# A change to a kernel

A Trainium2 kernel in raw Bass. Each change is traced through the code before it is run; then its result is given, and at the end why.

## The inputs

From the reference program:

~~~python
kernel_name = 'mk_recurrent_d2_jaxref_r8_05c400'
~~~

The reference program's inputs, by name, type and shape:

~~~text
L0_attn_X: float32 [4, 1024, 128]
L0_attn_W_qkv: float32 [128, 3072]
L0_attn_W_out: float32 [1024, 128]
L0_ffn_router_w: float32 [8, 128]
L0_ffn_w_fc: float32 [8, 512, 128]
L0_ffn_w_proj: float32 [8, 128, 512]
L0_ffn_shared_fc: float32 [512, 128]
L0_ffn_shared_proj: float32 [128, 512]
L1_attn_dt: float32 [64]
L1_attn_A: float32 [64]
L1_attn_Bmat: float32 [128, 64]
L1_attn_C: float32 [64, 128]
L1_attn_D: float32 [128]
L1_attn_norm_w: float32 [128]
L1_ffn_w_gate: float32 [352, 128]
L1_ffn_w_up: float32 [352, 128]
L1_ffn_w_down: float32 [128, 352]
~~~

## The kernel

This version passes the check below. Parts that the changes do not touch are left out, as marked.

~~~python
import concourse.bass as bass
from concourse import mybir
from contextlib import ExitStack
F32 = mybir.dt.float32
F32R = mybir.dt.float32r
U32 = mybir.dt.uint32
ALU = mybir.AluOpType
ACT = mybir.ActivationFunctionType
AX = mybir.AxisListType
B, T, D = 4, 1024, 128
NT = B * T
P = 128
TILES = NT // P
TPB = T // P
CH = 512
NCH = NT // CH
H, DH = 16, 64
PAIRS = H // 2
RING = 8
ADD0 = 8
E, FF = 8, 512
ROUTED = 2 * NT // CH + E - 1
ROW = D + 1
FT = FF // P
S = 64
INNER = 352
# ... lines 27 to 30 left out
def attention_early(nc, ctx, g):
    sb, pb, sem = g.scope(ctx)
    g.qkv = sb("qkv_raw", [P, PAIRS, 3, 2 * DH], F32)
    g.wout = sb("wout_raw", [P, PAIRS, D], F32)
    g.w_hi = sb("w_hi", [P, 2, 2 * DH], F32R)
    g.w_lo = sb("w_lo", [P, 2, 2 * DH], F32R)
# ... lines 37 to 55 left out
def layer0_norm_and_router(nc, ctx, g):
    sb, pb, sem = g.scope(ctx)
# ... lines 58 to 76 left out
    before = sb("before", [P, P], F32)
# ... lines 78 to 96 left out
    x_in = [sem(f"x_in{b}") for b in range(B)]
# ... lines 98 to 104 left out
    xt_ready = sem("xt_ready")
    hi_done = sem("hi_done")
    lo_done = sem("lo_done")
# ... lines 108 to 115 left out
    def tiles(b):
        return slice(b * TPB, (b + 1) * TPB)
    def cols(b):
        return slice(b * T, (b + 1) * T)
    with nc.Block() as block:
        @block.sync
        def _(sp):
# ... lines 123 to 133 left out
            rows, blank_rows = (t.rearrange("(k p n) d -> k p (n d)", k=4, p=P) for t in (g.rows, g.inp["blank_d"]))
# ... lines 135 to 138 left out
        def _(pool):
# ... lines 140 to 155 left out
            pool.sem_inc(g.add_done, ADD0 - 1)
# ... lines 157 to 160 left out
        def _(act):
            for b in range(B):
                act.wait_ge(xt_ready, b + 1)
                nc.scalar.activation(g.xh[:, cols(b)], ps_t[b % 2][:, :], ACT.Copy).then_inc(hi_done, 1)
# ... lines 165 to 168 left out
            nc.scalar.activation(g.w_hi[:, :, :], g.qkv[:, 0, 0:2, :], ACT.Copy).then_inc(g.w_staged, 1)
            act.wait_ge(gap_done, B)
            nc.scalar.activation(ratio[:, :], gap[:, :], ACT.Exp).then_inc(ratio_done, 1)
        @block.vector
        def _(v):
# ... lines 174 to 179 left out
            def moments(b):
                v.wait_ge(x_in[b], 16)
# ... lines 182 to 189 left out
                nc.vector.tensor_scalar(var_eps[:, b, :], mv[:, b, :, 1], LN_EPS, None, ALU.add).then_inc(var_done, 1)
# ... lines 191 to 196 left out
            def low(b):
                v.wait_ge(hi_done, b + 1)
                nc.vector.tensor_tensor(g.xl[:, cols(b)], ps_t[b % 2][:, :], g.xh[:, cols(b)].bitcast(F32), ALU.subtract).then_inc(lo_done, 1)
            def two_largest(b):
# ... lines 201 to 209 left out
                nc.vector.tensor_tensor(gap[:, r], top[:, r, 1], top[:, r, 0], ALU.subtract).then_inc(gap_done, 1)
# ... lines 211 to 217 left out
                nc.vector.tensor_tensor(picks[:, r, :], pick[0][:, r, :], pick[1][:, r, :], ALU.add).then_inc(picks_done, 1)
# ... lines 219 to 222 left out
            nc.vector.tensor_tensor(rw_lo[:, :], rw_raw[:, :], rw_hi[:, :].bitcast(F32), ALU.subtract).then_inc(rw_done, 1)
# ... lines 224 to 269 left out
        def _(pe):
            def transposed(b):
                pe.wait_ge(xn_done, b + 1)
                if b >= 2:
                    pe.wait_ge(lo_done, b - 1)
                for t in range(TPB):
                    ins = nc.tensor.transpose(ps_t[b % 2][:, t * P:(t + 1) * P], x_tok[:, b * TPB + t, :], g.ident[:, :])
                ins.then_inc(xt_ready, 1)
            def router(b):
                pe.wait_ge(lo_done, b + 1)
                if b >= 2:
                    pe.wait_ge(lg_done, b - 1)
                for t in range(TPB):
                    tok = slice(b * T + t * P, b * T + (t + 1) * P)
                    out = ps_lg[b % 2][:, t * E:(t + 1) * E]
                    nc.tensor.matmul(out, g.xh[:, tok], rw_hi[:, :], start=True, stop=False)
                    nc.tensor.matmul(out, g.xh[:, tok], rw_lo[:, :], start=False, stop=False)
                    ins = nc.tensor.matmul(out, g.xl[:, tok], rw_hi[:, :], start=False, stop=True)
                ins.then_inc(lg_ready, 1)
            pe.wait_ge(consts_in, 7 * 16)
            pe.wait_ge(rw_done, 2)
            transposed(0)
            transposed(1)
            router(0)
            transposed(2)
            router(1)
            transposed(3)
            router(2)
            router(3)
            pe.wait_ge(picks_done, B)
            pe.wait_ge(mh_done, 2)
# ... lines 301 to 506 stand in the diff
                nc.scalar.activation(r[:, q % NZ, :], ps_z[q % NZ][:, :], ACT.Relu).then_inc(relu_done, 1)
            def high(i, q):
                act.wait_ge(sq_done, NZ + i * NB + q + 1)
# ... lines 510 to 654 stand in the diff
    KT = T // P
    STEPS = 2 * KT
    VISITS = STEPS // 2
    SCALE = DH ** -0.5
    QW = 2 * FF * E // N
    QUARTERS = 2 * FF // QW
    EARLY = 3
    PARTS = 4
    ADDS = KT - 1
    P0 = 2
    PRESETS = 6
    HEADS = [slice(x * DH, (x + 1) * DH) for x in range(2)]
    qkv, wout, w_hi, w_lo, wv_hi, wv_lo, wo = g.qkv, g.wout, g.w_hi, g.w_lo, g.wv_hi, g.wv_lo, g.wo
    probs, psum_k, mask, ones, ones_r, mxw, V = g.probs, g.psum_k, g.mask, g.ones, g.ones_r, g.mxw, g.V
    w_in, preset, w_staged, wlo_staged, add_done = g.attn_w_in, g.preset, g.w_staged, g.wlo_staged, g.add_done
    k_hi, k_lo, q_hi, q_lo = ([sb(f"{name}{p}", [P, T], F32R) for p in range(2)] for name in ("k_hi", "k_lo", "q_hi", "q_lo"))
    shift = [sb(f"shift{h}", [P, CH], F32R) for h in range(2)]
    V_next = sb("V_next", [P, TPB, 4 * DH], F32)
    xs_hi = sb("xs_hi", [P, T], F32R)
    xs_lo = sb("xs_lo", [P, T], F32R)
# ... lines 675 to 681 left out
    we = sb("we_raw", [P, QW], F32)
# ... lines 683 to 688 left out
    ps_x = pb("ps_x", [P, CH])
# ... lines 690 to 698 left out
    hi_done = sem("qk_hi_done")
# ... lines 700 to 716 left out
    LAST = ["out0", "den1", "out1"]
# ... lines 718 to 720 left out
    READ = {"a": xa_done, "v": xv_done}
# ... lines 722 to 744 left out
    def chunk(name):
# ... lines 746 to 750 left out
    with nc.Block() as block:
        @block.sync
        def _(sp):
            def move(p):
                sp.dma_start(V[p][:, :, :], V_next[:, :, p * 2 * DH:(p + 1) * 2 * DH]).then_inc(v_moved[p], 16)
            def expert_part(n):
                rows, col = bass.ds(n // QUARTERS * P, P), n % QUARTERS * QW
                sp.wait_ge(we_lo_done, n + 1)
                sp.dma_start(g.w_split[rows, bass.ds(col, QW)], we_hi[:, :].bitcast(F32)).then_inc(we_out, 16)
                sp.dma_start(g.w_split[rows, bass.ds(col + 2 * FF, QW)], we_lo[:, :].bitcast(F32)).then_inc(we_out, 16)
            def load_part(n):
                sp.dma_start(we[:, :], g.inp["experts_d"][bass.ds(n // QUARTERS * P, P), bass.ds(n % QUARTERS * QW, QW)]).then_inc(we_in, 16)
# ... lines 763 to 765 left out
            with sp.Fori(0, N // 2) as i:
# ... lines 767 to 770 left out
                sp.dma_start(xs_hi[:, :].bitcast(F32), g.xh[:, batch].bitcast(F32)).then_inc(xs_in, 16)
                sp.dma_start(xs_lo[:, :].bitcast(F32), g.xl[:, batch].bitcast(F32)).then_inc(xs_in, 16)
# ... lines 773 to 782 left out
        def _(pe):
            def bank_free(n, name):
                names = FIRST if n is None else LAST if n is N else LIST
                at = names.index(name)
# ... lines 787 to 791 left out
            def projection(n, name, b):
                bank_free(n, name)
                if name == "K0":
                    pe.wait_ge(w_staged, 1 if n is None else n + 2)
                    pe.wait_ge(wlo_staged, 1 if n is None else n + 2)
                c = "QKV".index(name[0])
                tok = bass.ds(b * T + int(name[1]) * CH, CH)
# ... lines 799 to 801 left out
            def v_rows(n, name, par):
                bank_free(n, name)
                two = int(name[1]) + (par * 2 if n is not None else 0)
                if n is None:
                    hi, lo, w = g.xh, g.xl, slice(0, 2)
                else:
                    hi, lo, w = xs_hi, xs_lo, bass.ds((n // 2 + 1) % (PAIRS // 2) * 2, 2)
                    if two == 0:
                        pe.wait_ge(xs_in, n // 2 * 32 + 32)
                for t in range(2):
                    tok = slice((two * 2 + t) * P, (two * 2 + t + 1) * P)
# ... lines 813 to 895 left out
            for n, par in pairs(pe):
                b = (n + 1) // PAIRS % B
                for t in range(STEPS):
                    p = t // 2
                    unit, i = maximum(t)
                    other = 1 - par if unit > 1 else par
# ... lines 902 to 936 left out
        def _(act):
            def stage(n, par):
# ... lines 939 to 942 left out
            def read(n, name, par):
# ... lines 944 to 948 left out
                elif name[0] == "V":
                    two = int(name[1]) + (0 if n is None else 2 - 2 * par)
                    rows = V_next[:, two * 2:two * 2 + 2, :].rearrange("p t d -> p (t d)")
# ... lines 952 to 1041 left out
            def low(n, name, par):
                hi, lo = (k_hi, k_lo) if name[0] == "K" else (q_hi, q_lo)
                v.wait_ge(hi_done, rounded(n, name))
                nc.vector.tensor_tensor(lo[par][:, chunk(name)], ps_x[:, :], hi[par][:, chunk(name)].bitcast(F32), ALU.subtract).then_inc(xv_done, 1)
# ... lines 1046 to 1154 left out
def layer1(nc, ctx, g):
    sb, pb, sem = g.scope(ctx)
# ... lines 1157 to 1160 left out
    HALF = T // CH
    LAST = NCH - 1
# ... lines 1163 to 1201 left out
    up = sb("up", [P, 2, INNER], F32)
# ... lines 1203 to 1212 left out
    ps_x = ps_a[:, 0:CH]
# ... lines 1214 to 1216 left out
    ps_o = ps_d[:, 0:CH]
    x_in = [sem(f"x1_in{b}") for b in range(B)]
    c_in = sem("l1_consts_in")
    w_in = sem("l1_weights_in")
# ... lines 1221 to 1234 left out
    y_ready = sem("y_ready")
    y_done = sem("y_done")
# ... lines 1237 to 1257 left out
    o_done = sem("o_done")
    stored = sem("stored")
    def rows(b):
        return slice(b * TPB, (b + 1) * TPB)
    def blocks(ap):
        return ap.rearrange("p (n k) -> p n k", k=BLK)
# ... lines 1264 to 1288 left out
    with nc.Block() as block:
# ... lines 1290 to 1354 left out
            def body(c):
                n = streams_before(c)
                if not first(c):
                    pool.wait_ge(hT_ready, c)
                for i, end in enumerate((A_END, 2 * QS if no_input(c) else B_END)):
                    pool.wait_ge(q_step, steps_before(c) + end)
                    scaled(hq[:, i * HT:(i + 1) * HT, :].rearrange("p t (n k) -> p (t n) k", k=BLK), q_h[i],
                           n + i).then_inc(hq_done, 1)
                    if i == 0 and not last(c):
                        hidden(c + 1, 0)
                        hidden(c + 1, 1)
                if not no_input(c):
                    quantised_input(c + 3, steps_before(c) + X_END, n + 2)
            chunks(body)(pool)
        @block.scalar
        def _(act):
# ... lines 1371 to 1374 left out
            def weights():
                act.wait_ge(wT_ready, 1)
                for k in range(2):
                    nc.scalar.activation(wT_gu[:, k * INNER:(k + 1) * INNER], ps_c[:, k * CH:k * CH + INNER], ACT.Copy)
                for j, (lo, n) in enumerate(IB):
                    ins = nc.scalar.activation(wT_dn[0:n, j, :], ps_d[0:n, j * P:(j + 1) * P], ACT.Copy)
                ins.then_inc(wT_done, 1)
# ... lines 1382 to 1404 left out
            def gate(c):
                act.wait_ge(dn_ready, c + 1)
                if not first(c):
                    act.wait_ge(pr2_done, c)
                nc.scalar.activation(g1[:, :], ps_x, ACT.Silu).then_inc(g1_done, 1)
# ... lines 1410 to 1435 left out
            def body(c):
                if not first(c):
                    gate(c - 1)
                if not no_hidden(c):
                    input_T(c + 2)
                if first(c):
                    recurrence(0)
                if not no_result(c):
                    finish(c - 2)
                act.wait_ge(hT_ready, c + 1)
                for j, (lo, n) in enumerate(IB):
                    ins = nc.scalar.activation(hqT[0:n, j, :], ps_h[j][0:n, :], ACT.Copy)
                ins.then_inc(hT_done, 1)
                if not no_hidden(c):
                    gate_up(c + 2)
                if first(c):
                    recurrence(1)
# ... lines 1453 to 1457 left out
        def _(v):
# ... lines 1459 to 1476 left out
            def moments(b):
# ... lines 1478 to 1482 left out
                gate = g.gate[:, b * T:(b + 1) * T]
# ... lines 1484 to 1528 left out
            def body(c):
                hA, hB = ((h[:, bass.ds(c % 2, 1), i * HT:(i + 1) * HT, :].rearrange("p a t (n k) -> p (a t n) k", k=BLK),
                           *(a[:] for a in q_h[i])) for i in range(2))
                v.wait_ge(h_done, c * TC + HT)
                if not first(c):
                    v.wait_ge(hq_done, 2 * c - 1)
                quantise(nc, v, q_step, steps_before(c), [hA])
                if not no_result(c):
                    gated(c - 2)
                v.wait_ge(h_done, c * TC + TC)
                if not first(c):
                    v.wait_ge(hq_done, 2 * c)
                if no_input(c):
                    quantise(nc, v, q_step, steps_before(c) + QS, [hB])
                else:
                    v.wait_ge(xq_done, c + 3)
                    quantise(nc, v, q_step, steps_before(c) + QS, [hB, (input_rows(c + 3), *(a[:] for a in q_x))])
                if first(c):
                    states_of(1)
# ... lines 1548 to 1560 left out
        def _(pe):
            def attended(b):
                if b >= 2:
                    pe.wait_ge(x1_done, b - 1)
                for t in range(TPB):
                    tok = slice(b * T + t * P, b * T + (t + 1) * P)
                    ins = nc.tensor.transpose((ps_a, ps_b)[b % 2][:, t * P:(t + 1) * P], g.sT[:, tok], g.ident[:, :])
                ins.then_inc(prT_ready, 1)
            def weights():
                pe.wait_ge(wq_done, 2)
                pe.wait_ge(ud_done, 1)
                for k in range(2):
                    for j, (lo, n) in enumerate(IB):
                        nc.tensor.transpose(ps_c[:, k * CH + lo:k * CH + lo + n], wq_gu[0:n, 3 * k + j, :], g.ident[0:n, 0:n])
                for j, (lo, n) in enumerate(IB):
                    ins = nc.tensor.transpose(ps_d[0:n, j * P:(j + 1) * P], wq_dn[:, lo:lo + n], g.ident[:, :])
                ins.then_inc(wT_ready, 1)
# ... lines 1578 to 1599 left out
            def gate_up(c):
                pe.wait_ge(xqT_done, c + 1)
                for t in range(TC):
                    if not first(c) or t >= 2:
                        pe.wait_ge(sg_done, c * TC + t - 1)
                    tok = slice(t * P, (t + 1) * P)
                    nc.tensor.matmul(ps_gate[t % 2], xqT[:, tok], wT_gu[:, 0:INNER], start=True, stop=True)
                    nc.tensor.matmul(ps_up[t % 2], xqT[:, tok], wT_gu[:, INNER:2 * INNER], start=True, stop=True).then_inc(gu_ready, 1)
            def token_rows(c):
                pe.wait_ge(pr2_done, c + 1)
                for t in range(TC):
                    o = ps_o[:, t * P:(t + 1) * P]
                    nc.tensor.matmul(o, pr2[:, t * P:(t + 1) * P], g.ident[:, :], start=True, stop=False)
                    ins = nc.tensor.matmul(o, g.ident[:, :], x1[:, bass.ds(c * TC + t, 1), :].rearrange("p a d -> p (a d)"), start=False, stop=True)
                ins.then_inc(o_ready, 1)
# ... lines 1615 to 1622 left out
            pe.wait_ge(x1_done, B)
# ... lines 1624 to 1629 left out
            def recurrence(half):
                for c in range(half * NCH // 2, (half + 1) * NCH // 2):
                    q, k = divmod(c, HALF)
                    pe.wait_ge(scan_done, q // 2 + 1)
                    if c >= 2:
                        pe.wait_ge(y_done, c - 1)
                    r = slice(q % 2 * S, (q % 2 + 1) * S)
                    nc.tensor.matmul(ps_h[c % 2], cmat[r, :], states[r, q // 2, k * CH:(k + 1) * CH], start=True, stop=True).then_inc(y_ready, 1)
            def body(c):
                if not first(c):
                    pe.wait_ge(g1_done, c)
                if not no_hidden(c):
                    input_T(c + 2)
                if first(c):
                    pe.wait_ge(ud_done, B)
                    recurrence(0)
                    pe.wait_ge(y_done, NCH // 2)
                elif no_result(c):
                    pe.wait_ge(y_done, NCH)
                else:
                    token_rows(c - 2)
                    pe.wait_ge(o_done, c - 1)
                pe.wait_ge(hq_done, 2 * c + 2)
                for j, (lo, n) in enumerate(IB):
                    for t in range(TC):
                        ins = nc.tensor.transpose(ps_h[j][0:n, t * P:(t + 1) * P], hq[:, t, lo:lo + n], g.ident[:, :])
                ins.then_inc(hT_ready, 1)
                if not no_hidden(c):
                    gate_up(c + 2)
                pe.wait_ge(hT_done, c + 1)
                for j, (lo, n) in enumerate(IB):
                    ins = nc.tensor.matmul(ps_x, wT_dn[0:n, j, :], hqT[0:n, j, :], start=j == 0, stop=j == 2)
                ins.then_inc(dn_ready, 1)
                if first(c):
                    recurrence(1)
            chunks(body)(pe)
            token_rows(LAST - 1)
            pe.wait_ge(o_done, LAST)
            token_rows(LAST)
class Shared:
    def __init__(self, nc):
        self.nc = nc
    def scope(self, ctx):
        nc = self.nc
        def sb(name, shape, dt):
            return ctx.enter_context(nc.sbuf_tensor(name, shape, dt))
        def pb(name, shape):
            return ctx.enter_context(nc.psum_tensor(name, shape, F32))
        def sem(name):
            return ctx.enter_context(nc.semaphore(name))
        return sb, pb, sem
def program(nc, args, out):
    g = Shared(nc)
    g.inp = args
    g.out = out
    g.rows = nc.dram_tensor("rows", (ROUTED * CH, ROW), F32, kind="Internal").ap()
    g.w_split = nc.dram_tensor("w_split", (E * P, 4 * FF), F32, kind="Internal").ap()
    g.results = nc.dram_tensor("results", (2 * NT + ROUTED * CH, D), F32, kind="Internal").ap()
    with ExitStack() as ctx:
        sb, pb, sem = g.scope(ctx)
        g.ident = sb("ident", [P, P], F32)
        g.x_tok = sb("x_tok", [P, NT], F32)
        g.gate = g.x_tok
        g.sT = sb("sT", [P, NT], F32)
        with ExitStack() as layer0:
            sb0, _, _ = g.scope(layer0)
            g.xh = sb0("xh", [P, NT], F32R)
            g.xl = sb0("xl", [P, NT], F32R)
            g.weight = sb0("weight", [P, 2, TILES], F32)
            g.pos = sb0("pos", [P, 2, TILES], U32)
            g.tile_w = sb0("tile_w", [P, ROUTED], U32)
            with ExitStack() as early:
                attention_early(nc, early, g)
                with ExitStack() as stage:
                    layer0_norm_and_router(nc, stage, g)
# ... lines 1705 to 1713 stand in the diff
    c = np.ascontiguousarray
    def both(fc, proj):
        n = fc.shape[0]
        up = fc.transpose(0, 2, 1)
        dn = proj.transpose(0, 2, 1).reshape(n, FT, P, D).transpose(0, 2, 1, 3).reshape(n, P, FF)
        return c(np.concatenate([up, dn], axis=2).reshape(n * P, 2 * FF))
    wq = a["L0_attn_W_qkv"].reshape(D, PAIRS, 2 * DH, 3)
    carry = np.ones((P, E, TILES), np.float32)
    carry[:, :, 0] = 0.0
    blank = np.zeros((ROUTED * CH, ROW), np.uint32)
    blank[:, D] = 2 * NT + np.arange(ROUTED * CH)
    mask = np.zeros((2, DH, 4), np.float32)
    for j in range(4):
        mask[:, j, j] = -1.0
    return {
        "X": c(a["L0_attn_X"]),
        "ident_d": np.eye(P, dtype=np.float32),
        "iota8_d": c(np.broadcast_to(np.arange(E, dtype=np.float32), (P, E))),
        "router_wT": c(a["L0_ffn_router_w"].T),
        "before_d": np.triu(np.ones((P, P), np.float32), 1),
        "carry_d": carry,
        "tile_no_d": c(np.broadcast_to(np.arange(ROUTED, dtype=np.float32), (P, ROUTED))),
# ... lines 1736 to 1759 left out
    for name, value in layouts(np, {k: np.asarray(v) for k, v in inputs.items()}).items():
# ... lines 1761 to 1766 left out
~~~

## The check

Each version is built for the chip and then run in the instruction-level simulator with its race detector on. The run must end, and the outputs must be finite and agree with the reference within bounds. A version can fail by a data race, a semaphore race, a deadlock, NaN or inf, wrong values, a read of memory that it has not written, or a refusal by the build. The simulator fills memory that was never written with NaN and refuses most reads of bytes that still belong to an earlier tile.

## Change 1, to the kernel above

~~~diff
--- before.py
+++ after.py
@@ -301,206 +301,199 @@
             ones_of = picks[:, :, :].rearrange("p t e -> p (t e)")
             nc.tensor.matmul(ps_n[0][:, :], before[:, :], ones_of, start=True, stop=True).then_inc(n_ready, 1)
             nc.tensor.matmul(ps_n[1][:, :], ones[:, :], ones_of, start=True, stop=True).then_inc(n_ready, 1)
-def expert_tiles(nc, ctx, g, routed):
+def expert_tiles(nc, ctx, g):
     sb, pb, sem = g.scope(ctx)
-    tag = "r_" if routed else "s_"
-    NTI = ROUTED if routed else NCH
     NS = 4
-    NI = -(-NTI // NS)
+    NTI = ROUTED + NCH
     NB = NS * FT
-    LAST = NI - 1
-    NTL = NTI - LAST * NS
-    NBL = NTL * FT
+    LOOP = (1, ROUTED // NS)
+    LAST = (NTI - 1) // NS
     LAG = 5
     SPLIT = 2
     NZ = 4
     NH = 8
     NO = 2
-    NW = NS if routed else 1
     NX = 2
-    r = sb(tag + "relu", [P, NZ, CH], F32)
-    r2 = sb(tag + "relu2", [P, NH, CH], F32)
-    h_hi = sb(tag + "h_hi", [P, NH, CH], F32R)
-    h_lo = sb(tag + "h_lo", [P, NH, CH], F32R)
-    if routed:
-        w = [sb(f"{tag}w{s}", [P, 4 * FF], F32R) for s in range(NS)]
-        w_hi = [t[:, 0:2 * FF] for t in w]
-        w_lo = [t[:, 2 * FF:4 * FF] for t in w]
-        w_row = [sb(f"{tag}w_row{s}", [P, 1], U32) for s in range(NS)]
-        x_raw = [sb(f"{tag}x_raw{s}", [P, CH // P, ROW], F32) for s in range(NS)]
-        x_hi = [sb(f"{tag}x_hi{s}", [P, CH], F32R) for s in range(NX)]
-        x_lo = [sb(f"{tag}x_lo{s}", [P, CH], F32R) for s in range(NX)]
-        oT = [sb(f"{tag}oT{s}", [P, CH], F32) for s in range(NO)]
-        y_row = [sb(f"{tag}y_row{s}", [P, CH // P, D], F32) for s in range(NS)]
-        y_at = [sb(f"{tag}y_at{s}", [P, CH // P, 1], U32) for s in range(NS)]
-    else:
-        w_raw = sb("s_w_raw", [P, 2 * FF], F32)
-        w_hi = [sb("s_w_hi", [P, 2 * FF], F32R)]
-        w_lo = [sb("s_w_lo", [P, 2 * FF], F32R)]
-        oT_all = sb("s_oT", [P, NT], F32)
-        y = [sb(f"y{k}", [P, TILES, D], F32) for k in range(2)]
-    ps_z = [pb(f"{tag}ps_z{i}", [P, CH]) for i in range(NZ)]
-    ps_o = [pb(f"{tag}ps_o{i}", [P, CH]) for i in range(NO)]
-    ps_2 = pb(tag + "ps_2", [P, 2 * CH])
-    ps_x, ps_y = ps_2[:, 0:CH], ps_2[:, CH:2 * CH]
-    w_in = [sem(f"{tag}w_in{s}") for s in range(NS if routed else 1)]
-    z_ready = sem(tag + "z_ready")
-    relu_done = sem(tag + "relu_done")
-    sq_done = sem(tag + "sq_done")
-    hi_done = sem(tag + "hi_done")
-    lo_done = sem(tag + "lo_done")
-    down_done = sem(tag + "down_done")
-    o_done = sem(tag + "o_done")
-    y_ready = sem(tag + "y_ready")
-    if routed:
-        x_in = [sem(f"x_in{s}") for s in range(NS)]
-        row_done = sem("row_done")
-        at_done = sem("at_done")
-        places_begun = sem("places_begun")
-        store_begun = sem("store_begun")
-        weights_begun = sem("weights_begun")
-        xt_ready = sem("xt_ready")
-        xhi_done = sem("xhi_done")
-        xlo_done = sem("xlo_done")
-        y_done = sem("y_done")
-        y_out = [sem(f"y_out{s}") for s in range(NS)]
-    else:
-        whi_done = sem("s_whi_done")
-        wlo_done = sem("s_wlo_done")
-        y_in = [[sem(f"y_in{b}{k}") for k in range(2)] for b in range(B)]
-        sum_step = sem("sum_step")
-        sum_done = sem("sum_done")
-        gate_done = sem("gate_done")
-    def is_int(i, value):
-        return isinstance(i, int) and i == value
+    NY = 2
+    r = sb("e_relu", [P, NZ, CH], F32)
+    r2 = sb("e_relu2", [P, NH, CH], F32)
+    h_hi = sb("e_h_hi", [P, NH, CH], F32R)
+    h_lo = sb("e_h_lo", [P, NH, CH], F32R)
+    w = [sb(f"e_ew{s}", [P, 4 * FF], F32R) for s in range(NS)]
+    ws_raw = sb("e_ws_raw", [P, 2 * FF], F32)
+    ws = sb("e_ws", [P, 4 * FF], F32R)
+    x_raw = [sb(f"e_x_raw{s}", [P, CH // P, ROW], F32) for s in range(NS)]
+    x_hi = [sb(f"e_x_hi{s}", [P, CH], F32R) for s in range(NX)]
+    x_lo = [sb(f"e_x_lo{s}", [P, CH], F32R) for s in range(NX)]
+    oT = [sb(f"e_oT{s}", [P, CH], F32) for s in range(NO)]
+    y_row = [sb(f"e_y_row{s}", [P, CH // P, D], F32) for s in range(NS)]
+    y_at = [sb(f"e_y_at{s}", [P, CH // P, 1], U32) for s in range(NS)]
+    y = [[sb(f"e_y{k}{s}", [P, CH // P, D], F32) for k in range(2)] for s in range(NY)]
+    ps_z = [pb(f"e_ps_z{i}", [P, CH]) for i in range(NZ)]
+    ps_o = [pb(f"e_ps_o{i}", [P, CH]) for i in range(NO)]
+    ps_x = pb("e_ps_x", [P, CH])
+    ps_y = pb("e_ps_y", [P, CH])
+    w_in = [sem(f"e_w_in{s}") for s in range(NS)]
+    ws_in = sem("e_ws_in")
+    wshi_done = sem("e_wshi_done")
+    wslo_done = sem("e_wslo_done")
+    x_in = [sem(f"e_x_in{s}") for s in range(NS)]
+    at_done = sem("e_at_done")
+    xt_ready = sem("e_xt_ready")
+    xhi_done = sem("e_xhi_done")
+    xlo_done = sem("e_xlo_done")
+    z_ready = sem("e_z_ready")
+    relu_done = sem("e_relu_done")
+    sq_done = sem("e_sq_done")
+    hi_done = sem("e_hi_done")
+    lo_done = sem("e_lo_done")
+    down_done = sem("e_down_done")
+    o_done = sem("e_o_done")
+    y_ready = sem("e_y_ready")
+    y_done = sem("e_y_done")
+    y_out = [sem(f"e_y_out{s}") for s in range(NS)]
+    store_begun = sem("e_store_begun")
+    y_in = [sem(f"e_y_in{s}") for s in range(NY)]
+    sum_done = sem("e_sum_done")
+    gate_done = sem("e_gate_done")
+    def at(i, s):
+        return i * NS + s
     def near(i, k, n):
-        if k < 0:
-            return None if is_int(i, 0) else (i - 1, k + n)
-        if is_int(i, LAST):
-            return (i, k) if k < n * NTL // NS else None
-        return (i, k) if k < n else (i + 1, k - n)
-    def blocks(i):
-        return range(NBL if is_int(i, LAST) else NB)
+        turn, k = divmod(k, n)
+        j = i + turn if turn else i
+        if isinstance(i, int) and not 0 <= j * n + k < NTI * n // NS:
+            return None
+        return j, k
     def tile(i, s):
         return near(i, s, NS)
     def blk(i, q):
         return near(i, q, NB)
+    def is_routed(i, s):
+        return not isinstance(i, int) or at(i, s) < ROUTED
+    def tiles(i):
+        return [s for s in range(NS) if not isinstance(i, int) or at(i, s) < NTI]
     def turns(eng, body):
         body(0)
-        if LAST > 1:
-            with eng.Fori(1, LAST) as i:
-                body(i)
-        body(LAST)
-    def batch_at(i, s):
-        t = i * NS + s
-        return t // 2 - 2 if t % 2 == 0 and t >= 4 else None
+        with eng.Fori(*LOOP) as i:
+            body(i)
+        for i in range(LOOP[1], LAST + 1):
+            body(i)
+    def tail(lag, n):
+        last = NTI * n // NS
+        return [divmod(k, n) for k in range(last - lag, last)]
+    def on_pool(i, s):
+        return isinstance(i, int) and at(i, s) >= ROUTED + 2
     with nc.Block() as block:
         @block.sync
         def _(sp):
-            if not routed:
-                sp.dma_start(w_raw[:, :], g.inp["shared_d"]).then_inc(w_in[0], 16)
-                for b in range(B):
-                    for k in range(2):
-                        first = k * NT + b * T
-                        sp.dma_start(y[k][:, b * TPB:(b + 1) * TPB, :],
-                                     g.results[first:first + T, :].rearrange("(n p) d -> p n d", p=P)).then_inc(y_in[b][k], 16)
-                return
-            def load(i, s):
-                sp.dma_start(x_raw[s][:, :, :], g.rows[bass.ds((i * NS + s) * CH, CH), :].rearrange("(n p) d -> p n d", p=P)).then_inc(x_in[s], 16)
-            def reload(i, s):
-                sp.wait_ge(xt_ready, (i - 1) * NS + s + 1)
-                sp.wait_ge(at_done, (i - 1) * NS + s + 1)
-                load(i, s)
+            def rows(i, s):
+                if not (isinstance(i, int) and i == 0):
+                    sp.wait_ge(xt_ready, at(i, s) - NS + 1)
+                    sp.wait_ge(at_done, at(i, s) - NS + 1)
+                sp.dma_start(x_raw[s][:, :, :], g.rows[bass.ds(at(i, s) * CH, CH), :].rearrange("(n p) d -> p n d", p=P)).then_inc(x_in[s], 16)
+            def weights(i, s):
+                first = sp.value_load(g.tile_w[0:1, bass.ds(at(i, s), 1)], min_val=0, max_val=(E - 1) * P)
+                if not (isinstance(i, int) and i == 0):
+                    sp.wait_ge(down_done, NH + (at(i, s) - NS + 1) * FT)
+                sp.dma_start(w[s][:, :].bitcast(F32), g.w_split[bass.ds(first, P), :]).then_inc(w_in[s], 16)
+            def sums(v):
+                s = v % NY
+                if v >= NY:
+                    sp.wait_ge(sum_done, v - NY + 1)
+                for k in range(2):
+                    sp.dma_start(y[s][k][:, :, :],
+                                 g.results[k * NT + v * CH:k * NT + (v + 1) * CH, :].rearrange("(n p) d -> p n d", p=P)).then_inc(y_in[s], 16)
+            rows(0, 0)
+            weights(0, 0)
+            rows(0, 1)
+            weights(0, 1)
+            sp.dma_start(ws_raw[:, :], g.inp["shared_d"]).then_inc(ws_in, 16)
+            for s in range(2, NS):
+                rows(0, s)
+                weights(0, s)
+            with sp.Fori(*LOOP) as i:
+                for s in range(NS):
+                    rows(i, s)
+                    weights(i, s)
+            for u in range(LOOP[1] * NS, ROUTED):
+                rows(*divmod(u, NS))
+                weights(*divmod(u, NS))
             for s in range(NS):
-                load(0, s)
-            with sp.Fori(1, LAST) as i:
-                for s in range(NS):
-                    reload(i, s)
-            for s in range(NTL):
-                reload(LAST, s)
+                sp.wait_ge(y_out[s], 64 * len(range(s, ROUTED, NS)))
+            for v in range(NCH):
+                sums(v)
         @block.tensor
         def _(pe):
             def tokens(i, s):
                 pe.wait_ge(x_in[s], i * 16 + 16)
-                if not (is_int(i, 0) and s == 0):
-                    pe.wait_ge(xlo_done, i * NS + s)
+                if not (isinstance(i, int) and at(i, s) == 0):
+                    pe.wait_ge(xlo_done, at(i, s))
                 for t in range(CH // P):
                     ins = nc.tensor.transpose(ps_x[:, t * P:(t + 1) * P], x_raw[s][:, t, 0:D], g.ident[:, :])
                 ins.then_inc(xt_ready, 1)
+            def weights_of(i, s):
+                return w[s] if is_routed(i, s) else ws
             def up(i, q):
                 s, j = divmod(q, FT)
                 if j == 0:
-                    if routed:
-                        pe.wait_ge(xlo_done, i * NS + s + 1)
+                    if is_routed(i, s):
+                        pe.wait_ge(xlo_done, at(i, s) + 1)
                         pe.wait_ge(w_in[s], i * 16 + 16)
-                    elif is_int(i, 0) and s == 0:
-                        pe.wait_ge(wlo_done, 1)
+                    else:
+                        pe.wait_ge(wslo_done, 1)
                 pe.wait_ge(relu_done, i * NB + q + 1)
-                w = slice(j * P, (j + 1) * P)
-                if routed:
+                hi, lo = slice(j * P, (j + 1) * P), slice(2 * FF + j * P, 2 * FF + (j + 1) * P)
+                if is_routed(i, s):
                     xh, xl = x_hi[s % NX][:, :], x_lo[s % NX][:, :]
                 else:
-                    chunk = bass.ds((i * NS + s) * CH, CH)
+                    chunk = slice((at(i, s) - ROUTED) * CH, (at(i, s) - ROUTED + 1) * CH)
                     xh, xl = g.xh[:, chunk], g.xl[:, chunk]
-                wh, wl = w_hi[s % NW], w_lo[s % NW]
+                we = weights_of(i, s)
                 z = ps_z[q % NZ][:, :]
-                nc.tensor.matmul(z, wh[:, w], xh, start=True, stop=False)
-                nc.tensor.matmul(z, wh[:, w], xl, start=False, stop=False)
-                nc.tensor.matmul(z, wl[:, w], xh, start=False, stop=True).then_inc(z_ready, 1)
+                nc.tensor.matmul(z, we[:, hi], xh, start=True, stop=False)
+                nc.tensor.matmul(z, we[:, hi], xl, start=False, stop=False)
+                nc.tensor.matmul(z, we[:, lo], xh, start=False, stop=True).then_inc(z_ready, 1)
             def down(i, q):
                 s, j = divmod(q, FT)
                 if j == 0:
-                    pe.wait_ge(o_done, i * NS + s + 1)
+                    pe.wait_ge(o_done, at(i, s) + 1)
                 pe.wait_ge(lo_done, i * NB + q + 1)
-                w = slice(FF + j * P, FF + (j + 1) * P)
-                wh, wl = w_hi[s % NW], w_lo[s % NW]
+                hi, lo = slice(FF + j * P, FF + (j + 1) * P), slice(3 * FF + j * P, 3 * FF + (j + 1) * P)
+                we = weights_of(i, s)
                 o = ps_o[s % NO][:, :]
-                nc.tensor.matmul(o, wh[:, w], h_hi[:, q % NH, :], start=j == 0, stop=False)
-                nc.tensor.matmul(o, wl[:, w], h_hi[:, q % NH, :], start=False, stop=False)
-                nc.tensor.matmul(o, wh[:, w], h_lo[:, q % NH, :], start=False, stop=j == FT - 1).then_inc(down_done, 1)
+                nc.tensor.matmul(o, we[:, hi], h_hi[:, q % NH, :], start=j == 0, stop=False)
+                nc.tensor.matmul(o, we[:, lo], h_hi[:, q % NH, :], start=False, stop=False)
+                nc.tensor.matmul(o, we[:, hi], h_lo[:, q % NH, :], start=False, stop=j == FT - 1).then_inc(down_done, 1)
             def token_rows(i, s):
-                pe.wait_ge(o_done, NO + i * NS + s + 1)
-                pe.wait_ge(y_done, i * NS + s + 1)
+                pe.wait_ge(o_done, NO + at(i, s) + 1)
+                pe.wait_ge(y_done, at(i, s) + 1)
                 for t in range(CH // P):
                     ins = nc.tensor.transpose(ps_y[:, t * P:(t + 1) * P], oT[s % NO][:, t * P:(t + 1) * P], g.ident[:, :])
                 ins.then_inc(y_ready, 1)
-            def shared_rows(b):
-                pe.wait_ge(o_done, NO + 2 * b + 2)
-                if b:
-                    pe.wait_ge(sum_step, b)
-                for t in range(TPB):
-                    ins = nc.tensor.transpose(ps_2[:, t * P:(t + 1) * P], oT_all[:, b * T + t * P:b * T + (t + 1) * P], g.ident[:, :])
-                ins.then_inc(y_ready, 1)
             def body(i):
-                for q in blocks(i):
-                    s, j = divmod(q, FT)
-                    up(i, q)
-                    if routed and j == 0 and tile(i, s + 1):
-                        tokens(*tile(i, s + 1))
-                    if blk(i, q - LAG):
-                        down(*blk(i, q - LAG))
-                    if routed and j == 0 and tile(i, s - 3):
-                        token_rows(*tile(i, s - 3))
-                    if not routed and j == 0 and batch_at(i, s) is not None:
-                        shared_rows(batch_at(i, s))
+                for s in tiles(i):
+                    for j in range(FT):
+                        q = s * FT + j
+                        up(i, q)
+                        if j == 0 and tile(i, s + 1) and is_routed(*tile(i, s + 1)):
+                            tokens(*tile(i, s + 1))
+                        if blk(i, q - LAG):
+                            down(*blk(i, q - LAG))
+                        if j == 0 and tile(i, s - 3):
+                            token_rows(*tile(i, s - 3))
             pe.sem_inc(down_done, NH)
             pe.sem_inc(y_ready, NO)
-            if routed:
-                tokens(0, 0)
+            tokens(0, 0)
             turns(pe, body)
-            for q in range(NBL - LAG, NBL):
-                down(LAST, q)
-            if routed:
-                for s in range(NTL - 3, NTL):
-                    token_rows(LAST, s)
-                return
-            for b in range(2, B):
-                shared_rows(b)
+            for i, q in tail(LAG, NB):
+                down(i, q)
+            for i, s in tail(3, NS):
+                token_rows(i, s)
         @block.scalar
         def _(act):
             def tokens(i, s):
-                act.wait_ge(xt_ready, i * NS + s + 1)
-                nc.scalar.activation(x_hi[s % NX][:, :], ps_x, ACT.Copy).then_inc(xhi_done, 1)
+                act.wait_ge(xt_ready, at(i, s) + 1)
+                nc.scalar.activation(x_hi[s % NX][:, :], ps_x[:, :], ACT.Copy).then_inc(xhi_done, 1)
             def relu(i, q):
                 act.wait_ge(z_ready, i * NB + q + 1)
                 act.wait_ge(sq_done, i * NB + q + 1)
@@ -510,145 +503,124 @@
                 act.wait_ge(down_done, i * NB + q + 1)
                 nc.scalar.activation(h_hi[:, q % NH, :], r2[:, q % NH, :], ACT.Copy).then_inc(hi_done, 1)
             def result(i, s):
-                act.wait_ge(down_done, NH + (i * NS + s + 1) * FT)
-                if routed:
-                    act.wait_ge(y_ready, i * NS + s + 1)
-                    dst = oT[s % NO][:, :]
-                else:
-                    dst = oT_all[:, bass.ds((i * NS + s) * CH, CH)]
-                nc.scalar.activation(dst, ps_o[s % NO][:, :], ACT.Copy).then_inc(o_done, 1)
+                act.wait_ge(down_done, NH + (at(i, s) + 1) * FT)
+                act.wait_ge(y_ready, at(i, s) + 1)
+                nc.scalar.activation(oT[s % NO][:, :], ps_o[s % NO][:, :], ACT.Copy).then_inc(o_done, 1)
             def token_rows(i, s):
-                act.wait_ge(y_ready, NO + i * NS + s + 1)
-                if not is_int(i, 0):
+                act.wait_ge(y_ready, NO + at(i, s) + 1)
+                if not (isinstance(i, int) and i == 0):
                     act.wait_ge(y_out[s], i * 64)
-                nc.scalar.activation(y_row[s][:, :, :].rearrange("p t d -> p (t d)"), ps_y, ACT.Copy).then_inc(y_done, 1)
-            def gate(b):
-                act.wait_ge(sum_done, b + 1)
-                rows = g.gate[:, b * TPB * D:(b + 1) * TPB * D]
-                nc.scalar.activation(rows, rows, ACT.Silu).then_inc(gate_done, 1)
+                nc.scalar.activation(y_row[s][:, :, :].rearrange("p t d -> p (t d)"), ps_y[:, :], ACT.Copy).then_inc(y_done, 1)
+            def gate(v):
+                act.wait_ge(sum_done, v + 1)
+                part = g.gate[:, v * CH:(v + 1) * CH]
+                nc.scalar.activation(part, part, ACT.Silu).then_inc(gate_done, 1)
             def body(i):
-                for q in blocks(i):
-                    s, j = divmod(q, FT)
-                    relu(i, q)
-                    if blk(i, q - SPLIT):
-                        high(*blk(i, q - SPLIT))
-                    if routed and j == 0 and tile(i, s + 1):
-                        tokens(*tile(i, s + 1))
-                    if routed and j == 1 and tile(i, s - 3):
-                        token_rows(*tile(i, s - 3))
-                    if j == 3 and tile(i, s - 2):
-                        result(*tile(i, s - 2))
+                for s in tiles(i):
+                    for j in range(FT):
+                        q = s * FT + j
+                        relu(i, q)
+                        if blk(i, q - SPLIT):
+                            high(*blk(i, q - SPLIT))
+                        if j == 0 and tile(i, s + 1) and is_routed(*tile(i, s + 1)):
+                            tokens(*tile(i, s + 1))
+                        if j == 1 and tile(i, s - 3) and is_routed(*tile(i, s - 3)):
+                            token_rows(*tile(i, s - 3))
+                        if j == 3 and tile(i, s - 2):
+                            result(*tile(i, s - 2))
             act.sem_inc(relu_done, NZ)
             act.sem_inc(o_done, NO)
-            if routed:
-                act.sem_inc(y_done, 1)
-                tokens(0, 0)
-            else:
-                act.wait_ge(w_in[0], 16)
-                nc.scalar.activation(w_hi[0][:, :], w_raw[:, :], ACT.Copy).then_inc(whi_done, 1)
+            act.sem_inc(y_done, 1)
+            tokens(0, 0)
+            act.wait_ge(ws_in, 16)
+            nc.scalar.activation(ws[:, 0:2 * FF], ws_raw[:, :], ACT.Copy).then_inc(wshi_done, 1)
             turns(act, body)
-            for q in range(NBL - SPLIT, NBL):
-                high(LAST, q)
-            for s in range(NTL - 2, NTL):
-                result(LAST, s)
-            if routed:
-                for s in range(NTL - 3, NTL):
-                    token_rows(LAST, s)
-                return
-            for b in range(B):
-                gate(b)
+            for i, q in tail(SPLIT, NB):
+                high(i, q)
+            for i, s in tail(2, NS):
+                result(i, s)
+            for v in range(NCH):
+                gate(v)
         @block.gpsimd
         def _(pool):
-            if not routed:
-                return
-            def weight_rows(i, s):
-                if not is_int(i, 0):
-                    pool.wait_ge(down_done, NH + ((i - 1) * NS + s + 1) * FT)
-                nc.gpsimd.tensor_copy(w_row[s][:, :], g.tile_w[:, bass.ds(i * NS + s, 1)]).then_inc(row_done, 1)
-            def weights(s):
-                nc.gpsimd.indirect_dma_start(w[s][:, :].bitcast(F32), None, g.w_split[:, :],
-                                             bass.IndirectOffsetOnAxis(ap=w_row[s][:, 0:1], axis=0)).then_inc(w_in[s], 16)
-            def places(i, s):
-                pool.wait_ge(x_in[s], i * 16 + 16)
-                if not is_int(i, 0):
-                    pool.wait_ge(y_out[s], i * 64)
-                pool.sem_inc(places_begun, 1)
-                nc.gpsimd.tensor_copy(y_at[s][:, :, :], x_raw[s][:, :, D:ROW].bitcast(U32)).then_inc(at_done, 1)
             def store(i, s):
-                pool.wait_ge(at_done, i * NS + s + 1)
-                pool.wait_ge(y_done, i * NS + s + 2)
+                pool.wait_ge(at_done, at(i, s) + 1)
+                pool.wait_ge(y_done, at(i, s) + 2)
                 pool.sem_inc(store_begun, 1)
                 for t in range(CH // P):
                     nc.gpsimd.indirect_dma_start(g.results[:, :], bass.IndirectOffsetOnAxis(ap=y_at[s][:, t, 0:1], axis=0),
                                                  y_row[s][:, t, :], None).then_inc(y_out[s], 16)
-            def turn(i):
-                for s in range(NTL if is_int(i, LAST) else NS):
-                    ahead = tile(i, s + NS - 1)
-                    if ahead:
-                        weight_rows(*ahead)
-                        pool.wait_ge(row_done, ahead[0] * NS + ahead[1] + 1)
-                        pool.sem_inc(weights_begun, 1)
-                        weights(ahead[1])
-                    if tile(i, s - 3):
-                        store(*tile(i, s - 3))
-                    places(i, s)
-            for s in range(NS - 1):
-                weight_rows(0, s)
-            pool.wait_ge(row_done, NS - 1)
-            for s in range(NS - 1):
-                weights(s)
-            turns(pool, turn)
-            for s in range(NTL - 3, NTL):
-                store(LAST, s)
-            for s in range(NS):
-                pool.wait_ge(y_out[s], 64 * (NI if s < NTL else LAST))
+            def square(i, q):
+                pool.wait_ge(sq_done, NZ + i * NB + q)
+                pool.wait_ge(relu_done, NZ + i * NB + q + 1)
+                pool.wait_ge(lo_done, i * NB + q + 1)
+                nc.gpsimd.tensor_tensor(r2[:, q % NH, :], r[:, q % NZ, :], r[:, q % NZ, :], ALU.mult).then_inc(sq_done, 1)
+            with pool.Fori(0, ROUTED // NS) as i:
+                for s in range(NS):
+                    store(i, s)
+            for u in range(ROUTED // NS * NS, ROUTED):
+                store(*divmod(u, NS))
+            for u in range(ROUTED, NTI):
+                i, s = divmod(u, NS)
+                if on_pool(i, s):
+                    for j in range(FT):
+                        square(i, s * FT + j)
         @block.vector
         def _(v):
             def tokens(i, s):
-                v.wait_ge(xhi_done, i * NS + s + 1)
-                nc.vector.tensor_tensor(x_lo[s % NX][:, :], ps_x, x_hi[s % NX][:, :].bitcast(F32), ALU.subtract).then_inc(xlo_done, 1)
+                v.wait_ge(xhi_done, at(i, s) + 1)
+                nc.vector.tensor_tensor(x_lo[s % NX][:, :], ps_x[:, :], x_hi[s % NX][:, :].bitcast(F32), ALU.subtract).then_inc(xlo_done, 1)
+            def places(i, s):
+                v.wait_ge(x_in[s], i * 16 + 16)
+                if not (isinstance(i, int) and i == 0):
+                    v.wait_ge(y_out[s], i * 64)
+                nc.vector.tensor_copy(y_at[s][:, :, :], x_raw[s][:, :, D:ROW].bitcast(U32)).then_inc(at_done, 1)
             def square(i, q):
                 v.wait_ge(relu_done, NZ + i * NB + q + 1)
+                v.wait_ge(lo_done, i * NB + q + 1)
                 nc.vector.tensor_tensor(r2[:, q % NH, :], r[:, q % NZ, :], r[:, q % NZ, :], ALU.mult).then_inc(sq_done, 1)
             def low(i, q):
                 v.wait_ge(hi_done, i * NB + q + 1)
                 nc.vector.tensor_tensor(h_lo[:, q % NH, :], r2[:, q % NH, :], h_hi[:, q % NH, :].bitcast(F32), ALU.subtract).then_inc(lo_done, 1)
             gate = g.gate[:, :].rearrange("p (t d) -> p t d", d=D)
-            def weighted(b):
-                v.wait_ge(y_ready, NO + b + 1)
+            def weighted(i, s):
+                u = at(i, s)
+                n = u - ROUTED
+                v.wait_ge(y_ready, NO + u + 1)
+                v.wait_ge(y_in[n % NY], n // NY * 32 + 32)
                 for k in range(2):
-                    v.wait_ge(y_in[b][k], 16)
-                    for t in range(b * TPB, (b + 1) * TPB):
-                        other = ps_2[:, t % TPB * P:(t % TPB + 1) * P] if k == 0 else gate[:, t, :]
-                        ins = nc.vector.scalar_tensor_tensor(gate[:, t, :], y[k][:, t, :], g.weight[:, k, t:t + 1], other, ALU.mult, ALU.add)
-                    ins.then_inc((sum_step, sum_done)[k], 1)
+                    for t in range(CH // P):
+                        tok = n * CH // P + t
+                        other = ps_y[:, t * P:(t + 1) * P] if k == 0 else gate[:, tok, :]
+                        ins = nc.vector.scalar_tensor_tensor(gate[:, tok, :], y[n % NY][k][:, t, :], g.weight[:, k, tok:tok + 1],
+                                                             other, ALU.mult, ALU.add)
+                    ins.then_inc((y_done, sum_done)[k], 1)
                     if k == 0:
-                        v.wait_ge(sum_step, b + 1)
+                        v.wait_ge(y_done, u + 2)
             def body(i):
-                for q in blocks(i):
-                    s, j = divmod(q, FT)
-                    square(i, q)
-                    if blk(i, q - SPLIT):
-                        low(*blk(i, q - SPLIT))
-                    if not routed:
-                        if j == 0 and batch_at(i, s) is not None:
-                            weighted(batch_at(i, s))
-                        continue
-                    if j == 0 and tile(i, s + 1):
-                        tokens(*tile(i, s + 1))
+                for s in tiles(i):
+                    for j in range(FT):
+                        q = s * FT + j
+                        if not on_pool(i, s):
+                            square(i, q)
+                        if blk(i, q - SPLIT):
+                            low(*blk(i, q - SPLIT))
+                        if j == 0 and tile(i, s + 1) and is_routed(*tile(i, s + 1)):
+                            tokens(*tile(i, s + 1))
+                        if j == 2 and tile(i, s - 1) and is_routed(*tile(i, s - 1)):
+                            places(*tile(i, s - 1))
+                        if j == 1 and tile(i, s - 3) and not is_routed(*tile(i, s - 3)):
+                            weighted(*tile(i, s - 3))
+            v.sem_inc(lo_done, NH)
             v.sem_inc(sq_done, NZ)
-            if routed:
-                tokens(0, 0)
-            else:
-                v.wait_ge(whi_done, 1)
-                nc.vector.tensor_tensor(w_lo[0][:, :], w_raw[:, :], w_hi[0][:, :].bitcast(F32), ALU.subtract).then_inc(wlo_done, 1)
+            tokens(0, 0)
+            v.wait_ge(wshi_done, 1)
+            nc.vector.tensor_tensor(ws[:, 2 * FF:4 * FF], ws_raw[:, :], ws[:, 0:2 * FF].bitcast(F32), ALU.subtract).then_inc(wslo_done, 1)
             turns(v, body)
-            for q in range(NBL - SPLIT, NBL):
-                low(LAST, q)
-            if routed:
-                return
-            for b in range(2, B):
-                weighted(b)
+            for i, q in tail(SPLIT, NB):
+                low(i, q)
+            for i, s in tail(3, NS):
+                weighted(i, s)
 def layer0_attention(nc, ctx, g):
     sb, pb, sem = g.scope(ctx)
     N = B * PAIRS
@@ -1705,9 +1677,7 @@
                 with ExitStack() as stage:
                     layer0_attention(nc, stage, g)
             with ExitStack() as stage:
-                expert_tiles(nc, stage, g, True)
-            with ExitStack() as stage:
-                expert_tiles(nc, stage, g, False)
+                expert_tiles(nc, stage, g)
         with ExitStack() as stage:
             layer1(nc, stage, g)
 def layouts(np, a):
~~~

### Trace

1. The diff, hunk by hunk.
 - Setup: the two `expert_tiles` passes merge into one over NTI = 23 + 8 = 31 tiles, NB = 16, `LOOP` = (1, 5), `LAST` = 7. Buffers become `e_*`: four `w` slots, `ws`, and `y` in two slots. PSUM is `ps_z` ×4, `ps_o` ×2, `ps_x`, `ps_y`.
 - Sync: rows, weights (now `value_load` plus a dynamic DMA), shared weights, `sums`.
 - Tensor: routed/shared choice in `up` and `down`; `token_rows` for every tile.
 - Scalar: `result`, `token_rows`, `gate` re-indexed; the `ws` high half is rounded here.
 - Pool: weight gathers and `places` leave; stores stay; `square` added for tiles 25 to 30.
 - Vector: `places` arrives; `square` gains a wait on `lo_done`; `v.sem_inc(lo_done, NH)` added; `weighted` per 512-token chunk.
 - Program: one call replaces two.

2. Space. Held outside: ident 512, x_tok, sT, xh and xl 4 × 16384, weight and pos 512, tile_w 92, together 66652 bytes. Inside: relu 8192, r2/h_hi/h_lo 49152, w 32768, ws_raw 4096, ws 8192, x_raw 8256, x_hi/x_lo 8192, oT 4096, y_row 8192, y_at 64, y 8192, together 139392. The total is 206044 bytes, about 201 KiB. The Trainium skill's SBUF page gives about 208 KiB usable after the descriptor scratch, so the sum fits with some 6.8 KiB left. PSUM holds 4 + 2 + 1 + 1 = 8 banks, exactly the eight there are.

3. Index helpers. `near(0, -3, 4)` gives j = -1, k = 1, so -3 and `None`. `near(7, 3, 4)` gives 31, not below 31, so `None`. `tail(5, 16)`: last = 124, items 119 to 123, which are (7, 7) to (7, 11). In the symbolic loop i runs 1 to 4, tiles 4 to 19, all routed, and tile(4, 4) = 20 is routed too. Tiles 20 to 30 are unrolled with integers. The index sets are complete.

4. Weights through SP. Could `w[s]` be overwritten while in use? `sp.wait_ge(down_done, NH + (at(i, s) - NS + 1) * FT)` for tile 4 asks 8 + 4 = 12, the preset plus four downs of tile 0. Both `up` and `down` of tile 0 are finished by then, since matmuls complete in order. Partition 0 of `tile_w` is read as the first row; its filling is left out.

5. Could SP's serial order block? `rows(u + 1)` sits behind `weights(u)`, which needs the downs of tile u - 4, and needs `at_done` ≥ u - 2, which `places(u - 3)` gives at tile u - 2, j = 2. PE asks for those rows only at tile u, j = 0. `places(u)` needs the store of u - 4, which follows ACT's `token_rows(u - 4)` at tile u - 1. No cycle appears in these chains.

6. `lo_done`. All its printed users: `v.sem_inc(lo_done, NH)` raises it to 8 before any `low`; `low` adds 1 per block; `square` on both engines waits `i * NB + q + 1`; PE's `down` waits `pe.wait_ge(lo_done, i * NB + q + 1)`, an unchanged line. For `square` the preset makes sense: block 8 asks 9, so `low(0)` is done before `r2[0]` is rewritten, and block 0 passes on the preset. Question: does `down` still wait for the `low` of its own block?

7. By hand for block 0: `down(0, 0)` asks `lo_done` ≥ 1, and the preset already supplies 8. Without the preset the same line asked for `low(0)`. Now block 8 asks 9, which is `low(0)`, and block 123 asks 124, which is `low(115)`. Every down is released eight blocks early, except as other waits delay it.

8. Do other waits restore the order? `down(0, 0)` is issued after `up(0, 5)`. That waits `relu_done` ≥ 6, with preset 4, so `relu(0)` and `relu(1)` are done. ACT's order is `relu(0)`, `tokens(0, 1)`, `relu(1)`, `relu(2)`, `high(0)`. So `high(0)`, the writer of `h_hi[0]`, comes after `relu(2)`, which PE has not waited for. DVE's `low(0)`, the writer of `h_lo[0]`, comes after `high(0)`. The wait `o_done` ≥ 1 is met by its preset 2. Nothing orders `h_hi[:, 0, :]` or `h_lo[:, 0, :]` before their readers.

9. From the other side: `high(0)` waits `down_done` ≥ 1, met by PE's preset 8, so the write does not wait for the read either. The pair is unordered in both directions. Nor does a later wait rescue the steady state: before `down(q - 5)` PE knows only `relu(q - 4)`, and on ACT only `high(q - 7)` precedes that one. Blocks q - 6 and q - 5 are not covered.

10. Could a bad value be met before the race? After `relu(1)`, PE has up to three matmuls of `up(0, 5)` to run, while ACT has `relu(2)` and `high(0)`. The stale read is likely, and its slot may hold whatever earlier stages left or NaN. The race is at the pair of accesses itself.

11. Remaining places. `sq_done` has two incrementers, but Pool's `pool.wait_ge(sq_done, NZ + i * NB + q)` admits block q only after all earlier squares, and DVE does no square after tile 24; the increments are serial. `y_done` passes from ACT to DVE at tile 23: PE asks 24 = 1 + 23 before those rows, so all of ACT's are in. `weighted` chains k = 0 to k = 1 through `y_done` ≥ u + 2.

12. `sums` waits `y_out` for 6, 6, 6 and 5 stores of 64 each, matching 23 routed tiles; each `y` slot reloads only after `sum_done`, and the reader takes the full 32. Pool's `square` touches only SBUF, which its lack of PSUM access allows.

13. Weighing: spaces, indices, handovers and new DMAs close. The raised start of `lo_done` without a matching rise in `down`'s wait leaves the first down matmul unordered with `high(0)` and `low(0)`, on every schedule. The forecast is a data race on `h_hi` and `h_lo` between PE and ACT/DVE, with stale or NaN values as a later consequence.

Verdict before the run: it fails with a data race (chance of passing: 4 in 100).

### Result

The version failed with a data race.

~~~text
RaceCondition: Single-core race (core 0)
READ(e_h_hi) without proper synchronization with prior op WRITE(e_h_hi) which is Activation instruction #956, but this READ is only synchronized with Activation instructions through #954.
Prior Instruction I-4103 : ACT Activation wait:S[e_down_done]>=1 out=[dt.float32r@e_h_hi_set:[[4096, 128], [1, 512]]] in=[dt.float32@e_relu2_set:[[4096, 128], [1, 512]], 0, 1, 0] func=ActivationFunctionType.Copy  update:S[e_hi_done]++1
Current Instruction I-3207 :  PE Matmult wait:S[e_lo_done]>=1 out=[dt.float32@e_ps_o0_set:[[512, 128], [1, 512]]] in=[dt.float32r@e_h_hi_set:[[4096, 128], [1, 512]], dt.float32r@e_ew0_set+512:[[2048, 128], [1, 128]]] start_tensor_calc=True stop_tensor_calc=False tile_size=(128, 128) tile_position=(0, 0) 
~~~

## Trying a fix

Steps 6 to 9 found this: the Matmult's `e_lo_done` >= 1 is the wait of `down(0, 0)`, met by the preset 8, while ACT #956 is `high(0)`, whose `e_down_done` >= 1 is met by its own preset. The wait in `down` must add `NH`; other printed users already count correctly.

~~~diff
--- before.py
+++ after.py
@@ -458,5 +458,5 @@
                 if j == 0:
                     pe.wait_ge(o_done, at(i, s) + 1)
-                pe.wait_ge(lo_done, i * NB + q + 1)
+                pe.wait_ge(lo_done, NH + i * NB + q + 1)
                 hi, lo = slice(FF + j * P, FF + (j + 1) * P), slice(3 * FF + j * P, 3 * FF + (j + 1) * P)
                 we = weights_of(i, s)
~~~

Block 0 now asks 9, which only `low(0)` supplies, and that follows `high(0)` through `hi_done`; the last block asks 132, the final count of 8 + 124. No deadlock appears: `low(q)` needs relu and squares through q + 2, while PE has already issued `up(q + 5)`. No space is added. The squares keep their preset-based wait. A second fault in the late Pool squares, the DMAs or the shared tiles could still have been hidden, but their recounted handovers close. Chance of passing: 85 in 100.

The patched version passed the check.

The run confirms that the race is gone and that no hidden fault stops the check; the patched version was not run on a chip. The patch cures the fault: each down matmul again waits for the `low` of its own block. It gives up no part of the change. The line on deadlock before the run asks too much of the last blocks: Pool squares tiles 25 to 30, so there `low(q)` does not wait for the squares of the blocks after q, and the finding stands. The waits of `square` on both engines rightly count from the preset, and no other printed wait on `lo_done` needs mending.

## Why change 1 failed

A preset counts toward every wait on its semaphore, so a wait for real completions must ask for the preset as well. Before the change `lo_done` started at 0 and the unraised wait in `down` did stand for `low`, which itself follows `high`. The Trainium skill's overview says that engines run in parallel and synchronize only through semaphores, and that unsynced access to the same memory is a real hazard. A chip could therefore multiply stale halves (not run).

The trace in hindsight. The forecast was right. Steps 7 and 8 decided it, and they hold.

Step 9 goes too far when it says that no later wait rescues the steady state and that "Blocks q - 6 and q - 5 are not covered". `high(q - 7)` is indeed the last high before `relu(q - 4)`, but PE knows more than that: the first down of tile u also waits `o_done` ≥ u + 1, preset 2. From tile 2 on that needs `result(u - 2)`, which ACT issues after `high` of block 4u + 1, so this wait does cover `h_hi` for the first two blocks of those tiles. Their `h_lo`, and both halves of the other two blocks, stay uncovered, so the forecast stands.

The message settles the doubt in step 10: the race is reported first. Step 4 left the filling of `tile_w` to unprinted lines; the patched version passed with it.

To carry over. When a change raises the starting count of a semaphore, check every older wait on that semaphore: each one that stands for real completions must rise by the same amount, unless something else already orders the accesses that it guards.
